# A change to a kernel

A Trainium2 kernel in raw Bass. Each change is traced through the code before it is run; then its result is given, and at the end why.

## The inputs

From the reference program:

~~~python
kernel_name = 'mk_early_fusion_embed_d1_tok_img256_r4_73974f'
~~~

The reference program's inputs, by name, type and shape:

~~~text
x: float32 [64, 64, 64, 3]
x_txt: int32 [64, 77]
L0_tok_fc0_w: float32 [3, 32]
L0_tok_fc0_b: float32 [32]
L0_tok_ln0_g: float32 [32]
L0_tok_ln0_b: float32 [32]
L0_tok_w1r: float32 [4, 32, 32, 12, 12]
L0_tok_w1i: float32 [4, 32, 32, 12, 12]
L0_tok_w2r: float32 [4, 32, 32, 12, 12]
L0_tok_w2i: float32 [4, 32, 32, 12, 12]
L0_tok_conv_w: float32 [4, 32, 32]
L0_tok_conv_b: float32 [4, 32]
L0_tok_ln_g: float32 [4, 32]
L0_tok_ln_b: float32 [4, 32]
L0_tok_fc1_w: float32 [32, 128]
L0_tok_fc1_b: float32 [128]
L0_tok_fc2_w: float32 [128, 64]
L0_tok_fc2_b: float32 [64]
L0_tok_fc3_w: float32 [64, 1]
L0_tok_fc3_b: float32 [1]
L0_txt_token_emb: float32 [8000, 64]
L0_txt_instr_emb: float32 [1024, 64]
L0_txt_arg_emb: float32 [1024, 64]
L0_txt_gamma: float32 [64]
L0_txt_beta: float32 [64]
L0_attn_W_qkv: float32 [192, 64]
L0_attn_W_proj: float32 [64, 64]
L0_attn_b_proj: float32 [64]
L0_attn_temperature: float32 [1]
L0_ffn_route_id: int32 [64]
L0_ffn_Wi: float32 [128, 64]
L0_ffn_bi: float32 [128]
L0_ffn_Wr: float32 [2, 16, 128, 128]
L0_ffn_br: float32 [2, 16, 128]
L0_ffn_Ws: float32 [2, 1, 128, 128]
L0_ffn_bs: float32 [2, 1, 128]
L0_ffn_Wo: float32 [64, 128]
L0_ffn_bo: float32 [64]
~~~

## The kernel

This version passes the check below. Parts that the changes do not touch are left out, as marked.

~~~python
import numpy as np
import concourse.bass as bass
from concourse import mybir
from contextlib import ExitStack, nullcontext
F32 = mybir.dt.float32
I32 = mybir.dt.int32
ALU = mybir.AluOpType
ACT = mybir.ActivationFunctionType
AX = mybir.AxisListType
IMGS, Y, X, C = 64, 64, 64, 32
PAIRS = IMGS // 2
KX, KYH = 12, 12
KY = 2 * KYH
MODES = KYH * KX
LAYERS = 4
CH = C // 2
STEM = 0
# ... lines 18 to 26 left out
def at_least(eng, sem, value):
    if isinstance(value, int) and value <= 0:
        return
    eng.wait_ge(sem, value)
def waits_apart(eng, passed):
    eng.sem_inc(passed, 1)
def couple(step, i, per, pairs=2):
# ... lines 34 to 36 left out
def each_step(eng, step, drain, per):
    couple(step, 0, per)
    couple(step, 1, per)
    with eng.Fori(2, COUPLES - 1) as i:
        couple(step, i, per)
    couple(step, COUPLES - 1, per)
    couple(step, COUPLES, per, drain)
def behind(i, p, j, lag, per):
    n, j = divmod(per * p + j - lag, per)
    i, p = i + n // 2, n % 2
    if isinstance(i, int) and not 0 <= i < COUPLES:
        return None
    return i, p, j
def token_network(nc, t, tokens):
    with ExitStack() as ctx:
        def sb(name, shape, dt=F32):
            return ctx.enter_context(nc.sbuf_tensor(name, shape, dt))
        def sem(name):
            return ctx.enter_context(nc.semaphore(name))
# ... lines 56 to 72 left out
        sums, root, inv, step = ([sb(f"{n}{h}", [128, 2, 16]) for h in range(2)] for n in ("sums", "root", "inv", "step"))
# ... lines 74 to 133 left out
        ps = ctx.enter_context(nc.psum_tensor("ps", [128, 8, 512], F32))
        def is_last(s):
            return isinstance(s, int) and s == LAYERS
        def main_ps(s, h, u):
            return ps[:, u if is_last(s) else 2 * h + u, :]
        def quad_ps(h):
            return ps[:, 0, 128 * h:128 * h + 128]
        def channel_ps(q):
            return ps[:, 1 + q, 0:256]
        t_mid, t_last = ps[:, 4, :], ps[:, 2, :]
        z_mid, z_last = [ps[:, 5 + c, :] for c in range(2)], [ps[:, 6 + c, 0:128] for c in range(2)]
        x_ps = ps[:, 6, 0:2 * MODES]
        a_ps = ps[:, 7, 0:8 * TRIG * 2]
        hx_ps = ps[:, 5, 0:256]
        xs_ps = ps[:, 6:8, 0:MODES]
        ax_ps, xk_ps = ps[:, 7, MODES:MODES + XCH * TRIG * 2], ps[:, 7, 512 - MODES:512]
        f1_ps, f2_ps, f3_ps = ps[:, 4:8, :], ps[:, 4:6, :], ps[:, 3, :]
# ... lines 151 to 185 left out
        x_ready = sem("x_ready")
# ... lines 187 to 223 left out
        def where(i, p, h, lag):
            c = behind(i, p, h, lag, 2)
            return c and (2 * c[0] + c[1], c[2])
# ... lines 227 to 254 left out
        def _(sp):
# ... lines 256 to 289 left out
            def stem_step(i, p, h):
                g = 2 * i + p
                if behind(i, p, h, 0, 2):
                    if p == 0 and h == 0:
                        load_w(0, i)
                    if h == 1 and (nxt := behind(i, p, 0, -4, 2)):
# ... lines 296 to 298 left out
                if h == 0 and not (isinstance(i, int) and g == 0) and behind(i, p, h, 0, 2) and (nxt := behind(i, p, h, -2, 2)):
# ... lines 300 to 302 left out
                if c := where(i, p, h, 3):
                    store_h(0, *c)
            each_step(sp, stem_step, 2, 2)
# ... lines 306 to 322 left out
            def layer_pass(s):
                between(s, False)
                def step(i, p, h):
                    g = 2 * i + p
                    if p == 0 and h == 0 and behind(i, p, h, 0, 2):
                        load_w(s, i)
                    if nxt := where(i, p, h, -2):
# ... lines 330 to 332 left out
                    if h == 1 and behind(i, p, h, 0, 2) and (nxt := where(i, p, 0, -4)):
# ... lines 334 to 336 left out
                    if h == 0:
                        for lag in (3, 2):
                            if c := where(i, p, h, lag):
                                store_h(s, *c)
                each_step(sp, step, 2, 2)
            def last_pass(s):
                between(s, True)
                def step(i, p, h):
                    g = 2 * i + p
                    if behind(i, p, h, 0, 2) and (nxt := where(i, p, h, -4)):
# ... lines 347 to 353 left out
                    if h == 0 and (c := behind(i, p, 1, 4, 2)):
# ... lines 355 to 370 left out
                each_step(sp, step, 2, 2)
# ... lines 372 to 378 left out
        def _(pe):
            pe.wait_ge(const_in, NCONST)
            pe.wait_ge(consts_ready, CONSTS)
            def keep_awake(bank, columns, count):
                for _ in range(count):
                    if columns > 128:
                        moving = ident[:].unsqueeze(1).to_broadcast([128, columns // 128, 128])
                    else:
                        moving = ident[:, 0:columns]
                    nc.tensor.matmul(bank[:, 0:columns], ident[:], moving, start=True, stop=True)
# ... lines 389 to 434 left out
            def i1(s, g, first, end):
                if first == 0:
                    pe.wait_ge(gt_ready, rank(s, g) - PAIRS + 1)
                    pe.wait_ge(x_ready, PAIRS * s if isinstance(g, int) and g < 3 else rank(s, g) - 2)
# ... lines 439 to 462 left out
                pe.wait_ge(norm_ready, n + 2)
                pe.wait_ge(hc_ready, n + k)
                for a in range(4):
                    src = zt[h][:].rearrange("p u (n r) -> p (u n) r", r=8)[:, :, 2 * a + k]
                    last = nc.tensor.transpose(t_last[:, 128 * a:128 * a + 128], src, ident[:])
                last.then_inc(t_ready, 1)
            def f1(s, b, g, j):
                if j == 0:
                    pe.wait_ge(hp_ready, 4 * rank(s, g) + 4)
                pe.wait_ge(a_ready, 4 * rank(s, g) + j)
                for k in range(8):
                    for a in range(2):
                        for u in range(2):
                            row = 64 * a + 32 * u
                            last = nc.tensor.matmul(a_ps[row:row + 32, 2 * TRIG * k:2 * TRIG * k + 2 * TRIG],
                                                    hp[b][:, u, 8 * j + k].rearrange("p v r -> p (v r)"),
                                                    d1[:, a].rearrange("p x s -> p (x s)"),
                                                    start=True, stop=True, tile_position=(0, row))
                last.then_inc(a_psr, 1)
            def f2(s, b, g, m):
                if m == 0:
                    pe.wait_ge(a_ready, 4 * rank(s, g) + 4)
                    at_least(pe, x_ready, rank(s, g))
                for a in range(6):
                    for c in range(2):
                        o = KY * (6 * m + a)
                        last = nc.tensor.matmul(x_ps[64 * c:64 * c + 64, o:o + KY],
                                                asb[b][:, KX * m + 2 * a + c].rearrange("y c s -> y (c s)"),
                                                cy[:], start=True, stop=True, tile_position=(0, 64 * c))
                if m == 1:
                    last.then_inc(x_psr, 1)
            def turn_x(b, g, h):
                pe.wait_ge(norm_ready, 4 * g + 2 * h + 2)
                at_least(pe, hx_ready, 2 * g + h)
                for r in range(8):
                    q, a = divmod(r, 2)
                    last = nc.tensor.matmul(hx_ps[32 * q:32 * q + 16, 128 * a:128 * a + 128],
                                            hx[b].rearrange("p u k v r -> p (u k v) r")[:, :, 8 * h + r], ident[:],
                                            start=True, stop=True, tile_position=(0, 32 * q))
                last.then_inc(hx_psr, 1)
            def channels_out(g, h):
                pe.wait_ge(hx_ready, 2 * g + h + 1)
                at_least(pe, hc_ready, 4 * g + 2 * h)
                for q in range(4):
                    k = slice(32 * q, 32 * q + 32)
                    last = nc.tensor.matmul(channel_ps(q), f0x[k, 0, :], hxT[h][k], start=True, stop=True, tile_position=(32 * q, 0))
                    if q % 2:
                        last.then_inc(t_ready, 1)
            def f1_x(b, g):
                pe.wait_ge(norm_ready, 4 * g + 4)
                at_least(pe, xk_ready, g)
                for k in range(XCH):
                    for a in range(2):
                        for u in range(2):
                            row = 64 * a + 32 * u
                            last = nc.tensor.matmul(ax_ps[row:row + 32, 2 * TRIG * k:2 * TRIG * k + 2 * TRIG],
                                                    hx[b][:, u, k].rearrange("p v r -> p (v r)"),
                                                    d1[:, a].rearrange("p x s -> p (x s)"),
                                                    start=True, stop=True, tile_position=(0, row))
                last.then_inc(a_psr, 1)
            def f2_x(g):
                pe.wait_ge(a_ready, g + 1)
                at_least(pe, x_ready, g)
                for a in range(6):
                    for m in range(2):
                        for c in range(2):
                            row = 64 * m + 32 * c
                            last = nc.tensor.matmul(xk_ps[row:row + 2 * XCH, KY * a:KY * a + KY],
                                                    asx[:, KX * m + 2 * a + c].rearrange("y k s -> y (k s)"),
                                                    cy[:], start=True, stop=True, tile_position=(0, row))
                last.then_inc(xk_psr, 1)
            def modes_out(g):
                pe.wait_ge(xk_ready, g + 1)
                at_least(pe, x_ready, g)
                pe.wait_ge(a_ready, min(g + 2, PAIRS) if isinstance(g, int) else g + 2)
                for m in range(2):
                    k = slice(64 * m, 64 * m + 32 + 2 * XCH)
                    last = nc.tensor.matmul(xs_ps[:, m, :], f0x[k, 1, :], xk[k], start=True, stop=True, tile_position=(64 * m, 0))
                last.then_inc(x_psr, 1)
            def stem():
# ... lines 543 to 552 stand in the diff
                        f1_x(c[1], 2 * c[0] + c[1])
                    if c := behind(i, p, h, 2, 2):
# ... lines 555 to 563 stand in the diff
                    return nullcontext() if isinstance(g, int) else pe.If(g >= 2)
                def where_next(g):
                    return nullcontext() if isinstance(g, int) else pe.If(g < PAIRS - 1)
                def step(g):
                    edge = isinstance(g, int)
                    here = not edge or g < PAIRS
                    old, older = not edge or 1 <= g <= PAIRS, not edge or g >= 2
                    if here:
                        conv(s, 0, g, 0)
                    drain = edge and g == PAIRS
                    if older:
                        with where_older(g):
                            turn(s, 0, g - 2, 1, 1)
                            f2(s, 0, g - 2, 0)
                    if drain:
                        keep_awake(z_mid[0], 256, 1)
                    if old:
                        turn(s, 0, g - 1, 0, 0)
                    if older:
                        with where_older(g):
                            f2(s, 0, g - 2, 1)
                    if drain:
                        keep_awake(z_mid[0], 256, 1)
                    if old:
                        turn(s, 0, g - 1, 0, 1)
                    if drain:
                        keep_awake(z_mid[0], 512, 1)
                    if here:
                        widen(s, 0, g, 1)
                    if old:
                        f1(s, 0, g - 1, 0)
                    if here:
                        conv(s, 0, g, 1)
                    for j, piece in enumerate(((0, 6), (6, 11), (11, 16))):
                        if here:
                            with where_next(g):
                                i1(s, g + 1, *piece)
                        if drain:
                            keep_awake(z_mid[0], 128, 2)
                        if old and j == 2:
                            turn(s, 0, g - 1, 1, 0)
                        if old:
                            f1(s, 0, g - 1, j + 1)
                    if edge and g == 0:
                        keep_awake(ps[:, 7, :], 512, 3)
                    if edge and g == PAIRS + 1:
                        keep_awake(z_mid[0], 256, 1)
                    if not edge or g < PAIRS - 1:
                        with where_next(g):
                            widen(s, 0, g + 1, 0)
                widen(s, 0, 0, 0)
                step(0)
                with pe.Fori(1, PAIRS) as g:
                    step(g)
                step(PAIRS)
                step(PAIRS + 1)
            def mix(s):
                before = KY // 2 * (s - 1)
                pe.wait_ge(x_ready, PAIRS * s)
                pe.wait_ge(w_cent, COUPLES * s)
                pe.wait_ge(hc_ready, 4 * PAIRS * s)
                waits_apart(pe, passed)
                for e in range(KY // 2):
                    if e >= 4:
                        for b in range(2):
                            pe.wait_ge(gs_ready[b], before + e - 3)
                        waits_apart(pe, passed)
                    for a in range(6):
                        for j in range(2):
                            for b in range(2):
                                k, mode = slice(64 * b, 64 * b + 64), KY * a + 2 * e + j
                                last = nc.tensor.matmul(
                                    ps[64 * j:64 * j + 64, 2 * (e % 4) + b, 64 * a:64 * a + 64],
                                    xsb[k, mode, :], wsb[k, mode].rearrange("k s c -> k (s c)"),
                                    start=True, stop=True, tile_position=(64 * b, 64 * j))
                    last.then_inc(mix_ready, 1)
                pe.wait_ge(gs_ready[0], before + KY // 2 - 3)
                waits_apart(pe, passed)
                keep_awake(ps[:, 0, :], 512, 6)
                for b in range(2):
# ... lines 644 to 678 left out
            def last_pass(s):
                def step(i, p, h):
                    g = 2 * i + p
                    heads, c, nxt = where(i, p, h, 2), where(i, p, h, 1), where(i, p, h, -2)
                    for k in range(2):
                        if heads:
                            fc1_rows(*heads, k)
                        if k == 0 and behind(i, p, h, 0, 2):
                            widen(s, p, g, h)
                            conv(s, p, g, h)
                        if k == 1 and (d := where(i, p, h, 3)):
# ... lines 690 to 696 left out
                each_step(pe, step, 2, 2)
# ... lines 698 to 706 left out
                for e in range(2):
                    i1_last(0, 0, h, e)
            pe.wait_ge(zl_ready, 8)
            last_pass(LAYERS)
        @block.scalar
        def _(act):
            act.wait_ge(const_in, NCONST)
            act.wait_ge(consts_ready, CONSTS)
            def square(s, g, h, u):
                q = 2 * rank(s, g) + h
                act.wait_ge(main_ready, q + 1)
                at_least(act, var_ready, 2 * q + u - 1)
                if is_last(s):
                    dst = sql[u][:, :, 0:C, :].rearrange("p v c r -> p v (c r)")
                else:
                    dst = sq[u][:, 0:C, :].rearrange("p (v c) n -> p v (c n)", v=2)
                nc.scalar.activation(dst, main_ps(s, h, u).rearrange("p (v n) -> p v n", v=2), ACT.Square
                                     ).then_inc(sq_ready, 1)
            def gelu(s, g, h, u):
                if u == 0 and h == 0:
                    act.wait_ge(a_psr, 4 * rank(s, g))
                if u == 0 and h == 1:
                    act.wait_ge(t_ready, 4 * rank(s, g))
                act.wait_ge(zt_ready, 4 * (rank(s, g) - PAIRS) + 2 * h + u + 1)
                nc.scalar.activation(hp_unit(0, h, u), zt[h][:, u].rearrange("p (n r) -> p n r", r=8), ACT.Gelu
                                     ).then_inc(hp_ready, 1)
            def hc_copy(s, g, h, k):
                if k == 0:
                    at_least(act, h_out[h], 16 * rank(s, g))
                act.wait_ge(t_ready, 4 * rank(s, g) + 2 * h + k + 1)
                dst = ho[h][:, 4 * k:4 * k + 4].rearrange("p a n -> p (a n)")
                if s is STEM:
                    src = ps[:, 1 + 2 * k:3 + 2 * k, 0:256]
                    nc.scalar.activation(dst.rearrange("p (q n) -> p q n", q=2), src, ACT.Identity, bias=stem_gb[:, 1:2], scale=stem_gb[:, 0:1]
                                         ).then_inc(hc_ready, 1)
                else:
                    nc.scalar.copy(dst, t_mid).then_inc(hc_ready, 1)
            def stem_root(g, h):
                act.wait_ge(var_ready, 4 * g + 2 * h + 2)
                nc.scalar.activation(root[h][:], sums[h][:], ACT.Sqrt).then_inc(root_ready, 1)
            def affine(g, h, k):
                act.wait_ge(t_ready, 4 * rank(LAYERS, g) + 2 * h + k + 1)
                nc.scalar.activation(ho[h][:, 4 * k:4 * k + 4].rearrange("p a n -> p (a n)"), t_last, ACT.Identity,
                                     bias=lnp[:, 1:2], scale=lnp[:, 0:1]).then_inc(hc_ready, 1)
            def a_copy(s, b, g, j):
                act.wait_ge(a_psr, 4 * rank(s, g) + j + 1)
                nc.scalar.copy(asb[b][:, :, 8 * j:8 * j + 8, :].rearrange("p x g s -> p g x s"),
                               a_ps.rearrange("p (g x s) -> p g x s", g=8, s=2)).then_inc(a_ready, 1)
            def z_copy(s, g):
                act.wait_ge(z_psr, rank(s, g) - PAIRS + 1)
                nc.scalar.copy(z_part(zb[0], CH, CH), z_mid[1][0:64 + 2 * TRIG].rearrange("k (c e n) -> k c e n", c=CH, e=2)
                               ).then_inc(zb_ready[1], 1)
            def x_copy(s, g):
                act.wait_ge(x_psr, rank(s, g) + 1)
                dst = xsb[:, :, bass.ds(2 * g, 2)]
                if s is STEM:
                    nc.scalar.activation(dst, xs_ps.rearrange("p m k -> p k m"), ACT.Copy, scale=stem_gb[:, 2:3]).then_inc(x_ready, 1)
                else:
                    nc.scalar.copy(dst, x_ps.rearrange("p (m k) -> p k m", m=2)).then_inc(x_ready, 1)
            def coefficients(s, g, n):
                if n == 0:
                    act.wait_ge(gt_in[0], 96 * (rank(s, g) - PAIRS + 1))
                dst, src = gt[0][:, :, :, n, :], gin[:, :, n].rearrange("k m a c -> k c m a")
                if n == 0:
                    nc.scalar.copy(dst, src)
                else:
                    nc.scalar.activation(dst, src, ACT.Copy, scale=side[:]).then_inc(gt_ready, 1)
            def hx_copy(g, h):
                act.wait_ge(hx_psr, 2 * g + h + 1)
                at_least(act, t_ready, 4 * g + 2 * h - 2)
                nc.scalar.copy(hxT[h], hx_ps).then_inc(hx_ready, 1)
            def ax_copy(g):
                act.wait_ge(a_psr, g + 1)
                at_least(act, xk_psr, g)
                nc.scalar.copy(asx.rearrange("p x k s -> p k x s"), ax_ps.rearrange("p (k x s) -> p k x s", k=XCH, s=2)
                               ).then_inc(a_ready, 1)
            def xk_copy(g):
                act.wait_ge(xk_psr, g + 1)
                at_least(act, x_psr, g)
                nc.scalar.copy(xk, xk_ps).then_inc(xk_ready, 1)
# ... lines 787 to 792 stand in the diff
                        stem_root(g, h)
                    if out:
                        hc_copy(STEM, *out, 1)
                    if h == 1 and (c := where(i, p, h, 2)):
                        ax_copy(c[0])
                    if c := where(i, p, h, 2):
# ... lines 799 to 807 stand in the diff
                def even(i, p):
                    here, old, older, nxt = (where(i, p, 0, lag) for lag in (0, 2, 4, -2))
                    if here:
                        square(s, here[0], 0, 0)
                    if older:
                        hc_copy(s, older[0], 1, 1)
                    if here:
                        square(s, here[0], 0, 1)
                    if old:
                        gelu(s, old[0], 1, 0)
                        hc_copy(s, old[0], 0, 0)
                    if here and nxt:
                        coefficients(s, nxt[0], 0)
                    if old:
                        gelu(s, old[0], 1, 1)
                        hc_copy(s, old[0], 0, 1)
                    if older:
                        x_copy(s, older[0])
                    if here and nxt:
                        coefficients(s, nxt[0], 1)
                def odd(i, p):
                    here, old, nxt = (where(i, p, 0, lag) for lag in (0, 2, -2))
                    if old:
                        a_copy(s, 0, old[0], 0)
                    if here:
                        square(s, here[0], 1, 0)
                        square(s, here[0], 1, 1)
                    if old:
                        a_copy(s, 0, old[0], 1)
                        a_copy(s, 0, old[0], 2)
                    if nxt:
                        z_copy(s, nxt[0])
                    if old:
                        hc_copy(s, old[0], 1, 0)
                        a_copy(s, 0, old[0], 3)
                    if here:
                        gelu(s, here[0], 0, 0)
                        gelu(s, here[0], 0, 1)
                each_step(act, lambda i, p, h: odd(i, p) if h else even(i, p), 2, 2)
            def mix(s):
                for e in range(KY // 2):
                    stored(act, s, e)
                    act.wait_ge(mix_ready, KY // 2 * (s - 1) + e + 1)
                    nc.scalar.copy(gs[e % ROWBUFS][:, :, 1], by_group(ps[:, 2 * (e % 4) + 1, 0:KX * C])).then_inc(gs_ready[1], 1)
                    if e > 0:
                        store_rows(act, s, e - 1, 1)
                store_rows(act, s, KY // 2 - 1, 1)
                all_stored(act, s)
                load_rows(act, 0, 0, 1)
            def conv_weights(s):
                act.wait_ge(main_ready, 2 * PAIRS * s)
                nc.scalar.copy(cwl[:], cw[:, bass.ds(s - 1, 1)].rearrange("p a n -> p (a n)")).then_inc(cw_ready, 1)
            def gelu1(g, h, k):
                act.wait_ge(f1_psr, 4 * g + 2 * h + k + 1)
                for u in range(2):
                    nc.scalar.activation(a1[:, 2 * u:2 * u + 2, :], f1_ps[:, 2 * u:2 * u + 2, :], ACT.Gelu, bias=fc1b[:]
                                         ).then_inc(a1_ready, 1)
            def gelu2(g, h, k):
                act.wait_ge(f2_psr, 4 * g + 2 * h + k + 1)
                at_least(act, f3_psr, 2 * g + h - 1)
                nc.scalar.activation(a2h[h][k][:], f2_ps, ACT.Gelu, bias=fc2b[:]).then_inc(a2_ready, 1)
            def last_pass(s):
                def step(i, p, h):
                    heads, c = where(i, p, h, 2), where(i, p, h, 1)
                    for k in range(2):
                        if heads:
                            gelu1(*heads, k)
                        if k == 0 and behind(i, p, h, 0, 2):
                            square(s, 2 * i + p, h, 0)
                            square(s, 2 * i + p, h, 1)
                        if heads:
                            gelu2(*heads, k)
                        if c:
                            affine(*c, k)
                each_step(act, step, 2, 2)
            stem()
            act.sem_inc(hp_ready, 4 * PAIRS)
            act.wait_ge(late_in, NLATE)
            with act.Fori(1, LAYERS) as s:
                conv_weights(s)
# ... lines 888 to 898 left out
        def _(dve):
# ... lines 900 to 991 left out
            nc.vector.memset(ps[:, 4:8, :], 0.0).then_inc(consts_ready, 1)
# ... lines 993 to 1085 left out
            def w_sum(s, i):
                dve.wait_ge(w_in, 16 * (COUPLES * s + i + 1))
                if not (isinstance(i, int) and i == 0 and s is STEM):
# ... lines 1089 to 1091 left out
            def stem():
                def step(i, p, h):
                    old = behind(i, p, h, 1, 2)
                    here = behind(i, p, h, 0, 2)
# ... lines 1096 to 1101 left out
                    if p == 0 and h == 1 and here:
                        w_sum(STEM, i)
# ... lines 1104 to 1109 left out
            def layer(s):
                def even(i, p):
                    here, old = where(i, p, 0, 0), where(i, p, 0, 1)
# ... lines 1113 to 1124 left out
                def odd(i, p):
                    here, old = where(i, p, 1, 0), where(i, p, 1, 1)
# ... lines 1127 to 1138 left out
                    if nxt := where(i, p, 0, -2):
# ... lines 1140 to 1144 left out
                each_step(dve, lambda i, p, h: odd(i, p) if h else even(i, p), 2, 2)
            def last_pass(s):
                def step(i, p, h):
                    c, nxt = where(i, p, h, 1), where(i, p, h, -2)
# ... lines 1149 to 1151 left out
                    if behind(i, p, h, 0, 2):
# ... lines 1153 to 1155 left out
                    if behind(i, p, h, 0, 2):
                        reduce(s, 2 * i + p, h, 1)
                    if h == 1 and (soon := where(i, p, 0, -4)):
                        coefficients(p, soon[0])
                    if d := where(i, p, h, 3):
# ... lines 1161 to 1167 left out
                each_step(dve, step, 2, 2)
# ... lines 1169 to 1173 left out
            def mix(s):
                for e in range(KY // 2):
                    stored(dve, s, e)
                    dve.wait_ge(mix_ready, KY // 2 * (s - 1) + e + 1)
                    copy = nc.vector.tensor_copy(gs[e % ROWBUFS][:, :, 0], by_group(ps[:, 2 * (e % 4), 0:KX * C]))
# ... lines 1179 to 1186 left out
            dve.wait_ge(x_ready, PAIRS)
# ... lines 1188 to 1204 left out
        def _(pool):
# ... lines 1206 to 1211 left out
            def w_centre(s, i):
                k = COUPLES * s + i
                chunk = wsb[:, bass.ds(i * WCH, WCH)]
                if s is STEM and isinstance(i, int) and i == 0:
# ... lines 1216 to 1226 left out
            def run_pass(s, final=False):
                def step(i, p, h):
                    if behind(i, p, h, 0, 2):
# ... lines 1230 to 1233 left out
                each_step(pool, step, 0, 2)
            def stem():
                paced = 4 * (COUPLES - 2)
                for i in range(COUPLES):
                    for j in range(4):
                        if j == 1:
                            w_centre(STEM, i)
# ... lines 1241 to 1270 left out
def attention_and_experts(nc, t, tokens, out):
    with ExitStack() as ctx:
        def sb(name, shape, dt=F32):
            return ctx.enter_context(nc.sbuf_tensor(name, shape, dt))
        def sem(name):
            return ctx.enter_context(nc.semaphore(name))
# ... lines 1277 to 1323 left out
        ps = ctx.enter_context(nc.psum_tensor("pst", [128, 8, 512], F32))
        s_ps = ps[:, 0:2, 0:4 * KEYS]
        p_ps = ps[0:KEYS, 2:4, :]
        o_ps = ps[:, 4, 0:3 * HEADS * (HD + 1)]
        fr_ps = [ps[:, 5, :], ps[:, 6, :]]
        ff_ps = ps[:, 7, :]
# ... lines 1330 to 1381 left out
        def at(i, p, b, lag):
            return behind(i, p, b, lag, 3)
# ... lines 1384 to 1386 left out
        def _(sp):
# ... lines 1388 to 1415 left out
            each_step(sp, step, 3, 3)
# ... lines 1417 to 1419 left out
        def _(pe):
# ... lines 1421 to 1554 left out
            each_step(pe, step, 2, 3)
        @block.scalar
        def _(act):
# ... lines 1558 to 1630 left out
            each_step(act, step, 2, 3)
        @block.vector
        def _(dve):
# ... lines 1634 to 1746 left out
            each_step(dve, step, 3, 3)
        @block.gpsimd
        def _(pool):
# ... lines 1750 to 1794 left out
            each_step(pool, step, 2, 3)
def layouts(inp):
# ... lines 1797 to 1860 left out
    for b_ in range(3):
# ... lines 1862 to 1864 left out
        for m in range(2):
            mask[64 * m:64 * m + BLK, b_] = np.where(far, -1e30, 0)
    out["mask"] = mask
    head = np.where(np.arange(64)[:, None] // HD == np.arange(HEADS), HD ** -0.5, 0)
# ... lines 1869 to 1886 left out
    weight = np.where(kx == 0, 1.0, 2.0)[:, None] / (64 * 64)
# ... lines 1888 to 1915 left out
~~~

## The check

Each version is built for the chip and then run in the instruction-level simulator with its race detector on. The run must end, and the outputs must be finite and agree with the reference within bounds. A version can fail by a data race, a semaphore race, a deadlock, NaN or inf, wrong values, a read of memory that it has not written, or a refusal by the build. The simulator fills memory that was never written with NaN and refuses most reads of bytes that still belong to an earlier tile. The race detector takes semaphore waits and drains, with what follows from them, as order. Queue order serves between TensorE's matmuls and transposes, except in the row-tile case below; on another engine it does not order a compute instruction's write after an earlier compute instruction's read, whatever the distance. It also counts as data races, when nothing orders them, two engines on one PSUM bank and 32-partition quadrant, reads included; two matmuls from different row tiles of one tiling mode into one bank and quadrant; and two Pool instructions in which different Q7 cores both read or both write the same 16 partitions, the cores being counted from each operand's start partition. A wait on an engine's compute instruction covers its earlier compute instructions. Most reads of SBUF or PSUM bytes last written under another tensor's name are refused, padding included.

## Change 1, to the kernel above

~~~diff
--- before.py
+++ after.py
@@ -543,10 +543,12 @@
                 def step(i, p, h):
                     if behind(i, p, h, 0, 2):
                         widen_stem(p, i, h)
-                    if p == 1 and h == 1 and behind(i, p, h, 0, 2):
-                        at_least(pe, x_ready, 2 * i - 1)
+                    if h == 0 and (c := where(i, p, h, 5)):
+                        modes_out(c[0])
+                    if h == 1 and (c := where(i, p, h, 3)):
+                        at_least(pe, x_ready, c[0])
                         waits_apart(pe, passed)
-                        keep_awake(xs_ps[:, 0, :], 112, 3)
+                        keep_awake(ps[:, 6, :], 256, 1)
                     if c := where(i, p, h, 3):
                         channels_out(*c)
                     if h == 1 and (c := behind(i, p, h, 2, 2)):
@@ -555,9 +557,7 @@
                         turn_x(c[1], 2 * c[0] + c[1], h)
                     if h == 0 and (c := where(i, p, h, 3)):
                         f2_x(c[0])
-                    if h == 1 and (c := where(i, p, h, 4)):
-                        modes_out(c[0])
-                each_step(pe, step, 2, 2)
+                each_step(pe, step, 3, 2)
                 pe.sem_inc(a_psr, 3 * PAIRS)
             def layer(s):
                 def where_older(g):
@@ -787,6 +787,8 @@
             def stem():
                 def step(i, p, h):
                     g, out = 2 * i + p, where(i, p, h, 3)
+                    if h == 0 and (c := where(i, p, h, 5)):
+                        x_copy(STEM, c[0])
                     if out:
                         hc_copy(STEM, *out, 0)
                     if behind(i, p, h, 0, 2):
@@ -799,9 +801,7 @@
                         hx_copy(*c)
                     if h == 0 and (c := where(i, p, h, 3)):
                         xk_copy(c[0])
-                    if h == 1 and (c := where(i, p, h, 4)):
-                        x_copy(STEM, c[0])
-                each_step(act, step, 2, 2)
+                each_step(act, step, 3, 2)
                 act.sem_inc(a_ready, 3 * PAIRS)
                 act.sem_inc(sq_ready, 4 * PAIRS)
             def layer(s):
~~~

### Trace

1. The hunks, in order.
 - PE stem, removed: the keep_awake at p == 1, h == 1, with its wait `at_least(pe, x_ready, 2 * i - 1)` and target `xs_ps[:, 0, :]` (bank 6, 112 columns, 3 matmuls).
 - PE stem, added: `modes_out` at h == 0 with lag 5, placed after `widen_stem`. It touches banks 6 and 7, xk_ready, x_ready, a_ready and x_psr.
 - PE stem, added: a keep_awake at every h == 1 with lag 3, waiting `at_least(pe, x_ready, c[0])`, then `waits_apart`, then one matmul of 256 columns into `ps[:, 6, :]`.
 - PE stem, removed: `modes_out` at h == 1 with lag 4. The drain goes from 2 pairs to 3.
 - ACT stem: `x_copy(STEM, ...)` moves from the end of h == 1 (lag 4) to the head of h == 0 (lag 5). The drain goes from 2 to 3.

2. Index arithmetic. `where(i, p, h, lag)` calls `behind` with per = 2: `n, j = divmod(2 * p + h - lag, 2)`, then i + n // 2 and n % 2. With g = 2i + p and half-step t = 2g + h, the result is half-step t - lag.
 - Lag 5 at h == 0 gives t = 2g - 5, which is pair g - 3 with h 1.
 - Lag 3 at h == 1 gives t = 2g - 2, which is pair g - 1 with h 0.
 - Lag 3 at h == 0 gives pair g - 2.
 - The old lag 4 at h == 1 gives pair g - 2.
 COUPLES is set in a left-out line. The pairing of `2 * i + p` with PAIRS = 32 implies 16. The body of `couple` is also left out; its calls are taken as p outer and half inner, as the uses of its arguments require.

3. Does every pair still get its modes_out and x_copy?
 - First: i = 1, p = 0 gives divmod(-5, 2) = (-3, 1), so i becomes 1 - 2 = -1 and the result is None.
 - i = 1, p = 1 gives divmod(-3, 2) = (-2, 1), so i becomes 0, p 0: pair 0, at g = 3.
 - Middle: i = 7, p = 0 (g = 14) gives i = 5, p = 1: pair 11.
 - Last: i = 16, p = 2 gives divmod(-1, 2) = (-1, 1), i = 15, p = 1: pair 31, at g = 34.
 The third drain pair reaches that. At g = 34 the lag 3 calls would name pairs 32 and 33, and `not 0 <= i < COUPLES` returns None for both. Coverage is complete on both engines.

4. Operands of the new keep_awake. With columns = 256, `moving = ident[:].unsqueeze(1).to_broadcast([128, 2, 128])`, and the output is `bank[:, 0:256]`, 1 KiB within one 2 KiB bank. The PSUM page of the Trainium skill limits one matmul output to one bank, and this satisfies it. `ident` is read as in the existing calls, behind `const_in` and `consts_ready`.

5. Could the new keep_awake overwrite xs_ps before x_copy reads it? At (g, 1) the most recent modes_out issued on PE is that of pair g - 3, from (g, 0). Its reader is x_copy(g - 3), whose `.then_inc(x_ready, 1)` brings x_ready to g - 2. A guard on bank 6 therefore needs x_ready at g - 2. The new wait asks for `c[0]`, which step 2 puts at g - 1. The bytes are guarded with one to spare, which raises another question: can g - 1 be reached at all?

6. Is `at_least(pe, x_ready, c[0])` satisfiable? By hand on PE:
 - g = 0, h = 1: i = 0, p = 0 gives divmod(-2, 2) = (-1, 0), i = -1, None. No keep_awake.
 - g = 1, h = 1: i = 0, p = 1 gives n = 0, so c = (0, 0). `value <= 0` skips the wait. The matmul goes into bank 6, whose earlier DVE memset is ordered by consts_ready.
 - g = 2, h = 0: modes_out is None (step 3). The step goes on to other stem work such as f2_x(0), whose x_ready bound is 0 and skipped.
 - g = 2, h = 1: i = 1, p = 0 gives n = -1, i = 0, p = 1, so c = (1, 0). PE executes `wait_ge(x_ready, 1)`.
 In the stem x_ready is raised by `x_copy(STEM, ...)`. x_copy(0) starts with `act.wait_ge(x_psr, rank(s, g) + 1)`, taken as 1 for pair 0 of the stem. x_psr is raised in the stem by the last matmul of `modes_out`. modes_out(0) is issued by PE only at g = 3, h = 0, two positions behind the blocked wait on the same in-order stream. ACT also waits at its own (3, 0) head for that x_psr. The cycle is: PE wait at (2, 1), x_copy(0) on ACT, modes_out(0) on PE behind the wait.

7. Does the removed code show that x_ready starts at 0 and not higher? It waited for 2i - 1 at g = 2i + 1, that is g - 2. At g = 3 this was 1, met through modes_out(0), which stood at (2, 1). A head start on x_ready would also break the count in `dve.wait_ge(x_ready, PAIRS)` and leave `at_least(pe, x_ready, g)` in f2_x and modes_out one copy too weak to protect bank 7 and xs_ps. Nothing printed increments it elsewhere.

8. Does the same shortfall recur later? In the Fori body, say g = 14, h = 1: the wait is for 13, while modes_out has been issued through pair 11, so x_ready can reach 12. The mismatch is systematic, not an edge effect; g = 2 is simply met first.

9. The remaining moves, taken apart from that wait.
 - modes_out(g - 3) at (g, 0) needs xk_ready ≥ g - 2. xk_copy(g - 3) stands at ACT's (g - 1, 0), ahead of the moved x_copy.
 - It also needs a_ready ≥ g - 1, so ax_copy(g - 2), at ACT's (g - 1, 1). Also ahead.
 - For pair 31 the bound is min(33, 32) = 32, met by ax_copy(31) at (32, 1).
 - f2_x(g - 2) at (g, 0) wants x_ready ≥ g - 2. That is x_copy(g - 3), now at ACT's (g, 0) head and fed by the modes_out already issued in PE's same step. Its bank 7 writes therefore follow the read of xs_ps.
 - xk_copy(g - 2) wants x_psr ≥ g - 2, given by modes_out(g - 3).
 These moves form no cycle of their own.

10. Weighing. The moved modes_out and x_copy fit together, with the longer drain covering pair 31. The bank 6 overwrite is guarded too strongly: at each h == 1 from g = 2 on, PE asks for one more x_copy than its own earlier modes_out calls can enable. This holds on every schedule and comes before any output is produced. The forecast is a hang in the stem, PE at `wait_ge(x_ready, 1)` and ACT at the x_psr wait of x_copy(0). The left-out body of `couple` and of widen_stem are the only reservations.

Verdict before the run: it deadlocks (chance of passing: 3 in 100).

### Result

The version deadlocked.

~~~text
DeadlockException: Deadlock detected!
simulate(): machine quiescent with 9 timeline(s) still parked — deadlock:
  Core 0: ACT waits for PE, PE waits for ACT.
  The program has branches, so an instruction said to be still to come may never run.
  Core 0: ACT is stuck at I-5694 (Activation, kernel.py:740): t_ready (Sem126) is 4 and must be >= 5. PE I-1316 (Matmult, kernel.py:508) would add 1, but comes 4 instructions after I-1311, where PE is stuck; 68 more instructions would add to it.
  Core 0: PE is stuck at I-1311 (EventSemaphore, just before kernel.py:388): x_ready (Sem137) is 0 and must be >= 1. ACT I-5706 (Activation, kernel.py:763) would add 1, but comes 7 instructions after I-5694, where ACT is stuck; 15 more instructions would add to it.
  Core 0: DVE is stuck at I-7618 (TensorTensor, kernel.py:1025): main_ready (Sem114) is 6 and must be >= 7. PE I-1349 (Matmult, kernel.py:394) would add 1, but comes 34 instructions after I-1311, where PE is stuck; 29 more instructions would add to it.
  Core 0: SP is stuck at I-113 (EventSemaphore, just before kernel.py:286): hc_ready (Sem127) is 4 and must be >= 6. ACT I-5694 (Activation, kernel.py:740) would add 1, but ACT is stuck at it; 91 more instructions would add to it.
  Core 0: PL is stuck at I-9138 (EventSemaphore, just before kernel.py:1254): idx_ready (Sem172) is 0 and must
~~~

## Trying a fix

Step 6 found it: PE stands at the added `at_least(pe, x_ready, c[0])`, x_ready 0 against 1, at g = 2. ACT's t_ready 4 against 5, at `hc_copy`, follows from it. Step 5's bound, g - 2, is `c[0] - 1`. The message is cut in its PL entry.

~~~diff
--- before.py
+++ after.py
@@ -547,5 +547,5 @@
                         modes_out(c[0])
                     if h == 1 and (c := where(i, p, h, 3)):
-                        at_least(pe, x_ready, c[0])
+                        at_least(pe, x_ready, c[0] - 1)
                         waits_apart(pe, passed)
                         keep_awake(ps[:, 6, :], 256, 1)
~~~

At (g, 1) the wait becomes g - 2. `modes_out(g - 3)` and ACT's `x_copy` at its (g, 0) head supply that, and `f2_x` has already asked for it. At g = 1 and 2 the count is at most 0 and skipped, before any `modes_out`; in the drain at g = 32 it is 30, supplied by pair 29. The last read of bank 6 still precedes the filler. A hidden conflict in left-out stem code or the third drain pair remains possible. Chance of passing: 90 in 100.

The patched version passed the check.

The run confirms that `c[0] - 1` ends the circular wait and that the moved `modes_out` and `x_copy`, with three drain pairs, run together cleanly in the simulator; the patched version was not run on a chip. The patch cures the fault and gives up no part of the change. The bound equals the one that `f2_x` has already waited for at (g, 0), so it adds no order. No hunk was tested alone.

## Why change 1 failed

An engine blocked in its own stream cannot issue the later instruction that would release it; the rule comes from the code and the message. Before the change, `2 * i - 1` asked for g - 2 at g = 2i + 1, and the old `modes_out` at lag 4 had already reached pair g - 3 by then. The same circular wait would hang a chip (not run).

The trace in hindsight. The forecast was right. Step 6 decided it, by finding the unreachable x_ready ≥ 1 at g = 2, h = 1; step 8 correctly shows the shortfall of one at g = 14 (13 asked, 12 reachable).

Step 6 is false in "ACT also waits at its own (3, 0) head": ACT stops at (2, 1), in `hc_copy` for pair 1, on t_ready ≥ 5. Step 6 also says "two positions behind the blocked wait"; (3, 0) is one half-step after (2, 1). Step 10 repeats the first error with "ACT at the x_psr wait of x_copy(0)".

The result settles step 7's doubt: x_ready is 0 there. Steps 2 and 10 rested on the left-out body of `couple`, and step 10 also on `widen_stem`; the patched version supports step 9's moved calls.

To carry over. When a semaphore wait is added to a software pipeline, or a wait or its producer calls are moved, compute its bound and the highest count that the waiting engine's already issued work can enable, at the first trip with a positive bound, at a middle trip and in the drain. Then look at what else stands behind the wait, since the partner engine may block on that first.
